# A change to a kernel

A Trainium2 kernel in raw Bass. Each change is traced through the code before it is run; then its result is given, and at the end why.

## The inputs

The reference program's inputs, by name, type and shape:

~~~text
x: float32 [3125, 256]
src: int32 [53125]
dst: int32 [53125]
edge_attr_3: float32 [53125, 3]
L0_gnn_W: float32 [256, 256]
L0_gnn_a_src: float32 [8, 32]
L0_gnn_a_dst: float32 [8, 32]
L0_gnn_edge_W: float32 [256, 3]
L0_gnn_edge_b: float32 [256]
L0_gnn_bias: float32 [256]
L1_gnn_W1l: float32 [256, 256]
L1_gnn_b1l: float32 [256]
L1_gnn_W1r: float32 [256, 256]
L1_gnn_W2l: float32 [256, 256]
L1_gnn_b2l: float32 [256]
L1_gnn_W2r: float32 [256, 256]
L1_gnn_W3l: float32 [256, 256]
L1_gnn_b3l: float32 [256]
L1_gnn_W3r: float32 [256, 256]
L2_gnn_W: float32 [256, 256]
L2_gnn_b: float32 [256]
L3_gnn_W0: float32 [256, 256]
L3_gnn_al0: float32 [4, 64]
L3_gnn_ar0: float32 [4, 64]
L3_gnn_b0: float32 [256]
L3_gnn_W1: float32 [256, 256]
L3_gnn_al1: float32 [4, 64]
L3_gnn_ar1: float32 [4, 64]
L3_gnn_b1: float32 [256]
~~~

## The kernel

This version passes the check below. Parts that the changes do not touch are left out, as marked.

~~~python
import concourse.bass as bass
from concourse import mybir
from contextlib import ExitStack
F32 = mybir.dt.float32
I32 = mybir.dt.int32
BF16 = mybir.dt.bfloat16
F16 = mybir.dt.float16
ALU = mybir.AluOpType
ACT = mybir.ActivationFunctionType
AX = mybir.AxisListType
N, E, D = 3125, 53125, 256
P = 128
FC = D // P
TILES = -(-E // P)
# ... lines 15 to 17 left out
CW = 4 * P
CHUNKS = [(0, P)] + [(lo, CW) for lo in range(P, NPAD, CW)]
NCH = len(CHUNKS)
ROW_OF = [lo // P for lo, _ in CHUNKS]
ROWS = NPAD // P
WIDE = NPAD + P
BIG = 1.0e30
EPS = 1e-5
TW = D + 16
T = 8
NG = TILES // T
SLOTS = T + 1
LAYERS = [("gat_edge", 8, D + 16), ("sum", 0, D), ("sum", 0, D), ("sum", 0, D), ("sum", 0, D),
          ("gat", 4, D + 8), ("gat", 4, D + 8)]
NL = len(LAYERS)
ATT = [l for l in range(NL) if LAYERS[l][0] != "sum"]
LN_STAGES = [0, 3, 4, 6]
ROOT_STAGES = [0, 1, 2, 3]
MEAN_LAYERS = [1, 2, 3]
DEN_STAGES = [0, 3, 5, 6]
FROM_ACT_STAGES = [3, 4, 5, 6]
LOADS = 20
LOADED = 16 * LOADS
CONSTS = 4 + 3 * 5
SUMS = [l for l in range(NL) if LAYERS[l][0] == "sum"]
STORES = [[0, 0]]
for _c in range(NCH * (NL + 1)):
# ... lines 45 to 52 stand in the diff
SUM_BUFS = 4
PENS = 3 * P + 1
TQ = TILES // 4
PARTS = 3
LANDED_BEFORE = {l: 16 * T * NG // SUM_BUFS * ATT.index(l) for l in ATT}
PACK = 4
PACKS = TILES // PACK
SPAN = 36
KEYS = ROWS * SPAN
CP = 13
NCK = PACKS // CP
CC = CP * SPAN
HQ = 5
NQ = ROWS // HQ
PIECE = HQ * CC // 2
HALVES = ((0, 13), (13, ROWS))
KEY_BUFS = 8
LO_TILES = 16
MORE_STEPS = 11
def is_last(g):
    return isinstance(g, int) and g == NG - 1
def gnn_program(nc, a, out, stop):
    last_stage = NL - 1 if stop is None else stop
    ctx = ExitStack()
    with ctx:
        def sb(name, shape, dt=F32):
            return ctx.enter_context(nc.sbuf_tensor(name, shape, dt))
# ... lines 80 to 97 left out
        ident16 = sb("ident16", [P, P], BF16)
# ... lines 99 to 107 left out
        base = sb("base", [P, NG], I32)
        last = sb("last", [1, NG], I32)
        windows = sb("windows", [1, NG], I32)
# ... lines 111 to 117 left out
        iota16 = sb("iota16", [P, KEYS], F16)
# ... lines 119 to 126 left out
        high_row = high_rows.rearrange("p (h e) -> p h e", h=2)
# ... lines 128 to 183 left out
        u, t = [part[0], part[1]], [part[2], part[3]]
        st = part[3]
        diag = rows[:, 4 * FC * CW:4 * FC * CW + CW]
        scaled_at = 4 * FC * CW + CW + 2 * 4 * D
        scaled = [rows[:, scaled_at + b * FC * CW:scaled_at + (b + 1) * FC * CW].rearrange("p (f n) -> p f n", f=FC) for b in range(2)]
        def tb(w, b):
            at = 4 * FC * CW + CW + b * 4 * w
            return rows[:, at:at + 4 * w].rearrange("p (k w) -> p k w", k=4)
        dst_by_group = rT[0:NG, 0, 0:T * P].bitcast(I32)
        in_tile = rT[0:NG, 0, T * P:T * P + T * P // 2].bitcast(BF16)
        first_of_tile = rT[0:NG, 0, 2 * T * P + 16:2 * T * P + 24].bitcast(I32)
        seg_of_tile = rT[0:TQ, 1, 0:4 * (P + 2)].bitcast(I32).rearrange("p (j w) -> p j w", j=4)
        ends_of_tile = rT[0:TQ, 0, 2 * T * P:2 * T * P + 8].rearrange("p (j k) -> p j k", j=2)
        pens_of_tile = rT[0:TQ, 1, 640:640 + 4 * PENS].rearrange("p (j w) -> p j w", j=4)
        ps = ctx.enter_context(nc.psum_tensor("ps", [P, 8, 512], F32))
        h_ps = ps[:, 0:2, 0:TW]
        enc_ps = ps[:, 4, 0:2 * D].rearrange("p (t d) -> p t d", t=2)
        chunk_ps = [ps[:, 2 * b:2 * b + 2, 0:CC] for b in range(2)]
        adj_ps = [ps[:, 2 * b:2 * b + 2, 0:HALVES[0][1] * SPAN] for b in range(4)]
        more_adj_ps = ps[:, 4:6, 0:HALVES[0][1] * SPAN]
        more_ps = ps[:, 6:8, 0:SPAN]
        alT_ps = ps[0:64, 5, 0:P]
        carry_ps = ps[0:64, 5, P:P + 2]
        edge_ps = ps[0:1, 5, 132:276]
        back_ps = ps[:, 5, 320:384]
        resc_ps = ps[:, 5, 384:384 + FC]
# ... lines 210 to 215 stand in the diff
        gat_den_ps = [ps[0:4, 2 + b, D:D + P] for b in range(2)]
        edge_den_ps = [ps[0:9, 2 + b, D:D + P] for b in range(2)]
        gat_node_ps = [ps[:, 6 + b, 0:D + 4] for b in range(2)]
        edge_node_ps = [ps[:, 6 + b, 0:TW] for b in range(2)]
        tables = {l: nc.dram_tensor(f"table{l}", (NPAD, LAYERS[l][2]), F32, kind="Internal").ap() for l in ATT}
        scores = {l: nc.dram_tensor(f"scores{l}", (NPAD, 4 * PARTS), BF16, kind="Internal").ap() for l in (5, 6)}
        in_tiles = nc.dram_tensor("in_tiles", (NG, T * P), BF16, kind="Internal").ap()
        attr_parts = nc.dram_tensor("attr_parts", (4 * PARTS * PARTS, PAD_E), BF16, kind="Internal").ap()
        w_edge_parts = nc.dram_tensor("w_edge_parts", (PARTS, 4, D), BF16, kind="Internal").ap()
        pen_ends = nc.dram_tensor("pen_ends", (2, TILES), F32, kind="Internal").ap()
        adjacency = nc.dram_tensor("adjacency", (NCK * NQ * P, HQ * CC), F16, kind="Internal").ap()
        inverse_degrees = nc.dram_tensor("inverse_degrees", (1, NPAD), F32, kind="Internal").ap()
        pen_rows = nc.dram_tensor("pen_rows", (TILES, PENS), F32, kind="Internal").ap()
        loaded = sem("loaded")
        consts = sem("consts")
        built = sem("built")
        src_landed = [sem(f"src_landed{b}") for b in range(SUM_BUFS)]
        span_landed = [sem(f"span_landed{q}") for q in range(4)]
        high_landed = [sem("high_landed0"), sem("high_landed1")]
        attr_landed = [sem("attr_landed0"), sem("attr_landed1")]
        edge_turned_ready = sem("edge_turned_ready")
        h_ready = sem("h_ready")
        prod_ready = sem("prod_ready")
        reduced = sem("reduced")
        rows_free = sem("rows_free")
        seg_landed = [sem("seg_landed0"), sem("seg_landed1")]
# ... lines 242 to 244 left out
        turned_hot_ready = sem("turned_hot_ready")
# ... lines 246 to 317 left out
        class Steps:
            def __init__(self, eng, s):
                self.eng, self.s, self.base, self.k, self.i, self.per = eng, s, 0, 0, 0, 0
# ... lines 321 to 330 left out
            def wait(self, at):
                self.eng.wait_ge(self.s, at)
# ... lines 333 to 338 left out
        def wait_alone(eng, s, value):
            eng.wait_ge(s, value)
            eng.sem_inc(passed, 1)
        def pair_loop(eng, step):
            for par in range(2):
                step(par, 0, par)
            with eng.Fori(1, NG // 2 - 1) as i:
                for par in range(2):
                    step(2 * i + par, i, par)
            for par in range(2):
                step(NG - 2 + par, NG // 2 - 1, par)
        class Turns:
            def __init__(self, eng, name):
                self.eng, self.reg = eng, eng.alloc_register(name)
                eng.reg_mov(self.reg, 0)
            def now(self):
                return self.eng.snap(self.reg, min_val=0, max_val=NL * (NG + PACKS + N // P + 1))
            def next(self):
                self.eng.reg_add(self.reg, self.reg, 1)
# ... lines 358 to 362 left out
        def further_windows(eng, count, most, body):
            n = eng.value_load(count, min_val=1, max_val=most)
            with eng.If(n > 1):
                with eng.Fori(1, n) as w:
                    body(w)
            eng.end_ifs()
        def tables_stored(eng, c):
            if c >= 0 and c // NCH in SUMS:
                eng.wait_ge(parts_ready, c - NCH + 1)
            elif c >= 0:
                eng.wait_ge(stored[c % 2], STORES[c + 1][c % 2])
        def layer_done(eng, l):
            if l in ATT:
                eng.wait_ge(added, NG * (ATT.index(l) + 1) + 1)
                eng.wait_ge(windows_done, NG * (ATT.index(l) + 1))
            else:
                eng.wait_ge(layer_added, l)
        def store_tables(sp, s):
            last = s == last_stage
            for i, (lo, n) in enumerate(CHUNKS):
                nk, b = n // P, (NCH * (s + 1) + i) % 2
                sp.wait_ge(row_out, ROWS * (s + 1) + lo // P + nk)
                w = D if last else LAYERS[s + 1][2]
                to = out if last else tables[s + 1]
                sp.dma_start(to[lo:lo + n, :].rearrange("(k p) w -> p k w", p=P), tb(w, b)[:, 0:nk, :]).then_inc(stored[b], 16)
                if not last and s + 1 in scores:
                    sp.wait_ge(split_ready, NCH * (s - 4) + i + 1)
                    sp.dma_start(scores[s + 1][lo:lo + n, :].rearrange("(k p) w -> p k w", p=P),
                                 split[:, b, 0:nk, :]).then_inc(stored[b], 16)
            if last:
                for c in (NCH * (s + 2) - 2, NCH * (s + 2) - 1):
                    tables_stored(sp, c)
        def src_rows(l, par):
            W = LAYERS[l][2]
            at = par * T * TW
            return rows[:, at:at + T * W].rearrange("p (t w) -> p t w", t=T)
        def rows_landed(eng, l, par, h):
            eng.wait_ge(src_landed[par], LANDED_BEFORE[l] + (h + 1) * 16 * T)
# ... lines 401 to 408 stand in the diff
                step(g, g // SUM_BUFS, g % SUM_BUFS)
                if chain:
                    chain.flat()
            for g in range(SUM_BUFS):
                alone(g)
            body = 2 * SUM_BUFS
            with eng.Fori(0, NG // body - 1) as i:
                if chain:
                    chain.enter(i, 2 * per)
                for j in range(body):
                    step(body * i + SUM_BUFS + j, 2 * i + 1 + j // SUM_BUFS, j % SUM_BUFS)
                if chain:
                    chain.leave(NG // body - 1)
# ... lines 422 to 428 stand in the diff
            return j % 2, 2 * h + j // 2
        def edge_pe(pe, l, turns, sum_turns):
            mm = nc.tensor.matmul
            H = 8
            TH = T * H
            HS = H * SLOTS
            pe.wait_ge(row_out, ROWS * (l + 1))
            pe.wait_ge(aside, ASIDE + 16)
            def encode(m, j, h, q):
                par, turn = pair_of(j, h)
                if q == 0:
                    pe.wait_ge(attr_landed[par], 16 * (turn + 1))
                if not (q == 0 and isinstance(m, int) and m == 0):
                    pe.wait_ge(enc_copied, 4 * m + q)
                for i in range(2):
                    k = 2 * q + i
                    ins = mm(enc_ps[:, i, :], attr[:, par, k * P:(k + 1) * P], w_enc[:, :], start=True, stop=True)
                ins.then_inc(enc_ready, 1)
            def spread(m, j, h, q):
                par, turn = pair_of(j, h)
                if q == 0:
                    pe.wait_ge(edge_turned_ready, m + 1)
                pe.wait_ge(span_landed[q], 32 * (m + 1))
                if not (q == 0 and isinstance(m, int) and m == 0):
                    pe.wait_ge(prod_ready, 4 * m + q)
                for i in range(2):
                    k = 2 * q + i
                    ins = mm(ps[:, i, 0:TW], edge_turned[:, par, k, :], spans[:, k, :], start=True, stop=True)
                ins.then_inc(h_ready, 1)
            def turn_scores(n):
                if not (isinstance(n, int) and n == 0):
# ... lines 460 to 462 left out
            def edges(n):
                wait_alone(pe, scans_ready, n + 1)
                for j, ends in ((0, fwd[0:TH + 1, P - 1:P]), (1, bwd[0:TH + 1, 0:1])):
                    ins = mm(edge_ps[:, j * HS:(j + 1) * HS], ends, edge_perm[:, j, :, :].rearrange("p h s -> p (h s)"),
                             start=True, stop=True)
                ins.then_inc(last_ready, 1)
            def carries(n):
                wait_alone(pe, carry_ready, n + 1)
                for j in range(2):
                    ins = mm(carry_ps[0:TH, j:j + 1], carry_th[:, j, 0:TH], one[:, :], start=True, stop=True)
# ... lines 473 to 476 left out
            def rescales(n, b):
                wait_alone(pe, ex_ready, n + 1)
                for f in range(FC):
                    ins = mm(resc_ps[:, f:f + 1], head_of[H][:, f, :], resc_h[b % 2][0:H, :], start=True, stop=True)
                ins.then_inc(resc_ready, 1)
            def sum_tiles(par, b, ks):
                for k in ks:
                    ins = mm(edge_node_ps[par], edge_hot[par][:, k, :], src_rows(l, b)[:, k, 0:TW],
# ... lines 485 to 495 left out
            def turn_sums(g, b):
                par = b % 2
                pe.wait_ge(node_copied, g + 1)
                if not (isinstance(g, int) and g == 0):
# ... lines 500 to 556 left out
        def adjacency_pe(pe):
            mm = nc.tensor.matmul
            pe.wait_ge(row_out, ROWS)
            for j in range(PACKS):
                if j >= 4:
                    pe.wait_ge(adj_copied, 2 * (j - 3))
                for k in range(PACK):
# ... lines 564 to 568 left out
                    for h, (at, end) in enumerate(HALVES):
                        ins = mm(adj_ps[j % 4][:, h, 0:(end - at) * SPAN], lo, hot[:, at * SPAN:end * SPAN],
# ... lines 571 to 573 left out
        def sum_pe(pe, l, turns, sum_turns):
            mm = nc.tensor.matmul
            pe.wait_ge(row_out, ROWS * (l + 1))
            for c in range(NCK):
                if c > 1:
                    pe.wait_ge(window_added, PACKS * (l - 1) + CP * (c - 1))
                for q in range(NQ):
# ... lines 581 to 583 left out
                    for i in range(HQ):
                        t = HQ * q + i
                        for f in range(FC):
                            for k in range(PARTS):
                                ins = mm(chunk_ps[c % 2][:, f, :], xp[k][:, t, f * P:(f + 1) * P], ring[q][:, i, :],
                                         start=t == 0 and k == 0, stop=t == ROWS - 1 and k == PARTS - 1)
                    ins.then_inc(piece_used, 1)
            def window(w):
                pe.wait_ge(more_ready, turns.now() + 1)
                for k in range(PACK):
                    for h, (at, end) in enumerate(HALVES):
                        ins = mm(more_adj_ps[:, h, 0:(end - at) * SPAN], more_lo_hot[:, k, :], more_key_hot[:, k, at * SPAN:end * SPAN],
# ... lines 596 to 599 left out
                for t in range(ROWS):
                    for f in range(FC):
                        for k in range(PARTS):
                            ins = mm(more_ps[:, f, :], xp[k][:, t, f * P:(f + 1) * P], of_tile[:, t, :],
# ... lines 604 to 608 left out
        def gat_pe(pe, l, turns, sum_turns):
            mm = nc.tensor.matmul
            H = 4
            TH = T * H
            ag, gl = NG * ATT.index(l), NG * (l - 5)
            pe.wait_ge(row_out, ROWS * (l + 1))
            def spread_scores(n, j, h):
                par = j % 2
                pe.wait_ge(turned_hot_ready, gl + n + 1)
                pe.wait_ge(near_copied, gl + n + 1)
                for k in range(T):
                    for part in range(PARTS):
                        ins = mm(er_ps[:, k * H:(k + 1) * H], turned_hot[:, par, k, :],
# ... lines 622 to 626 left out
            def edges(n):
                wait_alone(pe, scans_ready, ag + n + 1)
                for j, ends in ((0, fwd[0:TH + 1, P - 1:P]), (1, bwd[0:TH + 1, 0:1])):
                    ins = mm(edge_ps[:, j * H * SLOTS:(j + 1) * H * SLOTS], ends,
                             perm[:, j, :, :].rearrange("p h s -> p (h s)"), start=True, stop=True)
                ins.then_inc(last_ready, 1)
            def carries(n):
                wait_alone(pe, carry_ready, ag + n + 1)
                for j in range(2):
                    ins = mm(carry_ps[0:TH, j:j + 1], carry_th[:, j, 0:TH], one[:, :], start=True, stop=True)
# ... lines 637 to 640 left out
            def rescales(n, par):
                if not (isinstance(n, int) and n == 0):
                    pe.wait_ge(rescaled, ag + n)
                wait_alone(pe, ex_ready, ag + n + 1)
                for f in range(FC):
                    ins = mm(gat_resc_ps[:, f:f + 1], head_of[H][:, f, :], resc_h[par][0:H, :], start=True, stop=True)
                ins.then_inc(resc_ready, 1)
            def sum_tiles(par, b, ks):
                for k in ks:
                    ins = mm(gat_node_ps[par], gat_hot[par][:, k, :], src_rows(l, b)[:, k, 0:D + H],
                             start=k == 0, stop=k == T - 1)
                return ins
            def sums(g, b, half, ks):
                if ks[0] == 0:
                    pe.wait_ge(onehot_ready, ag + g + 1)
                pe.wait_ge(msg_ready, 2 * (ag + g) + half + 1)
                return sum_tiles(b % 2, b, ks)
            def turned(par):
                for f in range(FC):
                    nc.tensor.transpose(gat_ps[par][:, f * P:(f + 1) * P], gat_sums[:, par, f * P:(f + 1) * P], ident[:, :])
                return nc.tensor.transpose(gat_den_ps[par], gat_sums[:, par, D:D + H], ident[:, :])
            def turn_sums(g, b):
                par = b % 2
                pe.wait_ge(node_copied, ag + g + 1)
                pe.wait_ge(windows_done, ag + g - 1)
                turned(par).then_inc(sum_ready, 1)
                def window(w):
                    pe.wait_ge(more_ready, turns.now() + 1)
                    sum_tiles(par, b, range(T)).then_inc(more_nodes, 1)
                    pe.wait_ge(more_copied, sum_turns.now() + 1)
                    turned(par).then_inc(more_summed, 1)
# ... lines 672 to 694 stand in the diff
                if j > 1:
                    pe.wait_ge(near_held, 4 * (l - 5) + j - 1)
                for w in range(4 * PARTS):
                    ins = mm(near_ps[j % 2][:, w // 4, w % 4, :], near_of_tile[:, j, :].rearrange("p (n w) -> p n w", w=4 * PARTS)[:, :, w],
                             ident16[0:TQ, 0:TQ], start=True, stop=True)
                ins.then_inc(near_turned, 1)
            pe.wait_ge(near_held, 4 * (l - 4))
            spread_scores(0, 0, 0)
            turn_scores(0)
            edges(0)
            carries(0)
            turn_back(0)
            spread_scores(1, 1, 0)
            rescales(0, 0)
            gat_loop(pe, step)
        def node_pe(pe, s):
            mm = nc.tensor.matmul
            cb, rb = NCH * (s + 1), ROWS * (s + 1)
            last = s == last_stage
            root = s in ROOT_STAGES and not last
            w = D if last else LAYERS[s + 1][2]
            if s >= 0:
                layer_done(pe, s)
            if s in LN_STAGES:
                lb = NCH * LN_STAGES.index(s)
            def source(i):
# ... lines 721 to 726 left out
            def factors(i):
# ... lines 728 to 732 left out
                elif i > 0:
                    pe.wait_ge(to_act, NCH * FROM_ACT_STAGES.index(s) + i)
                if s == 3:
                    ins = mm(ps[:, 0, 0:n], deg_row[:, :], den[0:9, lo:lo + n], start=True, stop=True)
                else:
                    H = LAYERS[s][1]
                    pe.wait_ge(inv_ready, NCH * ATT.index(s) + i + 1)
                    for f in range(FC):
                        ins = mm(ps[:, f, 0:n], head_of[H][:, f, :], inv[0:H, i % 2, 0:n], start=True, stop=True)
                ins.then_inc(den_bc, 1)
            def mean(i):
                n = CHUNKS[i][1]
                pe.wait_ge(v_ready, lb + i + 1)
                for f in range(FC):
                    ins = mm(ps[:, 3, 0:n], mean_w[:, :], u[i % 2][:, f, 0:n], start=f == 0, stop=f == 1)
                ins.then_inc(mean_ready, 1)
            def variance(i):
# ... lines 750 to 753 left out
                for k in range(n // P):
                    for f in range(FC):
                        ins = mm(ps[:, 2, k:k + 1], t[i % 2][:, f, k * P:(k + 1) * P], mean_w[:, 0:1],
                                 start=f == 0, stop=f == 1)
                ins.then_inc(var_ready, 1)
            def spread_rstd(i):
                n = CHUNKS[i][1]
                pe.wait_ge(diag_ready, lb + i + 1)
                mm(ps[:, 2, 0:n], mean_w[:, :], diag[:, 0:n], start=True, stop=True).then_inc(rstd_ready, 1)
            def roots(i):
                n = CHUNKS[i][1]
                if i > 0:
                    pe.wait_ge(root_held, NCH * ROOT_STAGES.index(s) + i)
                wr = w_root[s + 1] if s < 3 else w_table[4]
                x = source(i)
                for f in range(FC):
                    for k in range(FC):
                        ins = mm(ps[:, 4 + f, 0:n], wr[:, k, f * P:(f + 1) * P], x[:, k, :], start=k == 0, stop=k == 1)
# ... lines 772 to 780 left out
            def table_row(x, k, into):
# ... lines 782 to 784 left out
                else:
                    for f in range(FC):
                        ins = mm(into, x[:, f, k * P:(k + 1) * P], w_table[s + 1][:, f, 0:w],
# ... lines 788 to 814 left out
        def edge_act(act, l):
            H = 8
            TH = T * H
            def hot(g, par, half):
                if half == 0:
                    if isinstance(g, int) and g == 0:
# ... lines 821 to 831 left out
            def encoded(m, q):
                at = 4 * m + q
                act.wait_ge(enc_ready, at + 1)
                if not (isinstance(at, int) and at < 2):
# ... lines 836 to 883 left out
        def gat_act(act, l):
            H = 4
            TH = T * H
            ag, gl = NG * ATT.index(l), NG * (l - 5)
# ... lines 888 to 902 left out
            def near_group(n, par):
                if not (isinstance(n, int) and n < 2):
                    act.wait_ge(er_ready, gl + n - 1)
# ... lines 906 to 936 left out
        def node_act(act, s):
# ... lines 938 to 940 left out
            if s in LN_STAGES:
                lb = NCH * LN_STAGES.index(s)
            if s in FROM_ACT_STAGES:
                fb = NCH * FROM_ACT_STAGES.index(s)
# ... lines 945 to 965 left out
            def roots_out(i):
                lo, n = CHUNKS[i]
                if s in ROOT_STAGES and not last:
                    act.wait_ge(root_ready, NCH * ROOT_STAGES.index(s) + i + 1)
# ... lines 970 to 1005 left out
        def edge_dve(dve, l, ch, turns, sum_turns):
# ... lines 1007 to 1012 left out
            def turned_hots(x, j, h):
                par, turn = pair_of(j, h)
                dve.wait_ge(high_landed[par], 16 * (turn + 1))
                V.tensor_scalar(edge_turned[:, par, :, :].rearrange("p t e -> p (t e)"), high_row[:, par, :], rank[:, 0:1],
# ... lines 1017 to 1022 left out
            def reductions(m, q):
                if q == 0 and not (isinstance(m, int) and m == 0):
# ... lines 1025 to 1033 left out
            def scans(n, j, h):
                par, turn = pair_of(j, h)
                tables_landed(dve, l, par, turn)
                dve.wait_ge(alT_ready, n + 1)
                aT, pn = alT_ps[0:TH, :], pens[0:TH, par, 0:P + 1]
                V.tensor_tensor_scan(fwd[0:TH, :], pn[:, 0:P], aT, -BIG, ALU.add, ALU.max)
                V.tensor_tensor_scan(bwd[0:TH, ::-1], pn[:, 1:P + 1][:, ::-1], aT[:, ::-1], -BIG, ALU.add,
                                     ALU.max).then_inc(scans_ready, 1)
# ... lines 1042 to 1107 left out
            def step(g, h, j):
# ... lines 1109 to 1114 left out
                if not (isinstance(g, int) and g == 0):
# ... lines 1116 to 1123 left out
                if n is not None:
                    scans(n, *of_n)
# ... lines 1126 to 1155 left out
            scans(0, 0, 0)
# ... lines 1157 to 1166 left out
            add_group(NG - 1, 1)
        def adjacency_dve(dve):
# ... lines 1169 to 1176 left out
            for t in range(TILES):
# ... lines 1178 to 1181 left out
                V.tensor_scalar(key_hot[t % KEY_BUFS], iota16[:, :], key[:, t:t + 1], None, ALU.is_equal).then_inc(key_made, 1)
        def sum_dve(dve, l, turns, sum_turns, more_turns):
# ... lines 1184 to 1216 left out
            def window(w):
# ... lines 1218 to 1229 left out
                turn, back, keys = more_at[:, 2:3], more_at[:, 3:4], more_at[:, 4:8]
                early_by, late_by = more_at[:, 8:12], more_at[:, 12:16]
                then(V.tensor_tensor(turn, of_w, more_before[:, bass.ds(j, 1)], ALU.subtract))
                then(V.tensor_scalar(back, turn, -float(SPAN), None, ALU.mult))
# ... lines 1234 to 1239 left out
                then(V.scalar_tensor_tensor(at_of, turn, float(SPAN), pack[:, bass.ds(j, 1)], ALU.mult, ALU.add))
                for k in range(PACK):
                    V.tensor_scalar(more_key_hot[:, k, :], iota16[:, :], keys[:, k:k + 1], None, ALU.is_equal)
                V.tensor_tensor(more_lo_hot, iota[:, 0:P].unsqueeze(1).broadcast_to([P, PACK, P]),
                                lo_of[:, bass.ds(j * PACK, PACK)].unsqueeze(2).broadcast_to([P, PACK, P]), ALU.is_equal).then_inc(more_ready, 1)
                at = V.value_load(at_of[0:1, :], min_val=0, max_val=N)
                dve.wait_ge(more_nodes, sum_turns.now() + 1)
                for h, (lo, hi) in enumerate(HALVES):
                    ins = V.tensor_copy(more_adj[:, lo * SPAN:hi * SPAN], more_adj_ps[:, h, 0:(hi - lo) * SPAN])
                ins.then_inc(more_copied, 1)
                sum_turns.next()
                dve.wait_ge(more_summed, turns.now() + 1)
                win = acc[:, :, bass.ds(at, SPAN)]
                if mean:
                    then(V.tensor_tensor(weighed[0], more_ps, norm[:, bass.ds(at, SPAN)].unsqueeze(1).broadcast_to([P, FC, SPAN]), ALU.mult))
                else:
                    then(V.tensor_copy(weighed[0], more_ps))
                assert steps[0] == MORE_STEPS
                V.tensor_tensor(win, win, weighed[0], ALU.add).then_inc(more_added, 1)
                dve.wait_ge(more_added, turns.now() + 1)
                turns.next()
                more_turns.next()
            further_windows(dve, more_total[0:1, 0:1], PACKS, window)
            dve.sem_inc(layer_added, 1)
        def gat_dve(dve, l, ch, turns, sum_turns):
            V = nc.vector
            H = 4
            TH = T * H
            HS = H * SLOTS
            ag, gl = NG * ATT.index(l), NG * (l - 5)
            node_reg = dve.alloc_register(f"node{l}")
# ... lines 1271 to 1277 stand in the diff
                rows_landed(dve, l, b, h)
# ... lines 1279 to 1285 stand in the diff
                V.tensor_tensor_scan(bwd[0:TH, ::-1], pn[:, 1:P + 1][:, ::-1], aT[:, ::-1], -BIG, ALU.add,
                                     ALU.max).then_inc(scans_ready, 1)
            def carry(n, par):
                dve.wait_ge(last_ready, ag + n + 1)
                pr = gat_pen_row[0:1, par * 2 * HS:(par + 1) * 2 * HS]
                V.tensor_tensor_scan(carry_row[0:1, 0:HS], pr[:, 0:HS], edge_ps[:, 0:HS], -BIG, ALU.add, ALU.max)
                ch.then(V.tensor_tensor_scan(carry_row[0:1, HS:2 * HS][:, ::-1], pr[:, HS:2 * HS][:, ::-1],
                                             edge_ps[:, HS:2 * HS][:, ::-1], -BIG, ALU.add, ALU.max))
                V.tensor_copy(perm[TH:TH + 1, 0, :, 0:1],
                              carry_row[0:1, 0:HS].rearrange("o (h s) -> o h s", h=H)[:, :, T:SLOTS])
                into = carry_row[0:1, 0:2 * (HS + 1)].rearrange("o (j x) -> o j x", j=2)[:, :, 0:HS]
                V.tensor_copy(carry_th[:, :, 0:TH].rearrange("o j (t h) -> o j h t", h=H),
                              into.rearrange("o j (h s) -> o j h s", h=H)[:, :, :, 0:T]).then_inc(carry_ready, 1)
            def maxima(n, par):
                dve.wait_ge(scans_ready, ag + n + 1)
                ch.then(V.tensor_tensor(gat_max_ps, fwd[0:TH, :], bwd[0:TH, :], ALU.max))
                dve.wait_ge(carryT_ready, ag + n + 1)
                for j, into in ((0, gat_max_ps), (1, segmax[0:TH, :])):
                    ch.then(V.scalar_tensor_tensor(into, pens[0:TH, par, P + 1 + j * P:2 * P + 1 + j * P],
                                                   carry_ps[0:TH, j:j + 1], gat_max_ps, ALU.add, ALU.max))
                V.tensor_tensor(shifted[0:TH, :], alT_ps[0:TH, :], segmax[0:TH, :], ALU.subtract)
                V.tensor_scalar(rescale[0:H, :], carry_ps[0:H, 0:1], segmax[0:H, 0:1], 0.0, ALU.subtract,
                                ALU.min).then_inc(shift_ready, 1)
                dve.sem_inc(seg_free, 1)
            def messages(g, b, half):
                if half == 0:
                    dve.wait_ge(ex_ready, ag + g + 1)
# ... lines 1313 to 1330 left out
                dve.wait_ge(added, ag + g + 1)
                dve.wait_ge(rescaled, ag + g + 1)
                dve.wait_ge(sum_ready, ag + g + 1)
                add_window(node, par).then_inc(added, 1)
                def window(w):
                    for k in range(T):
                        ins = V.tensor_scalar(gat_hot[par][:, k, :], iota[:, bass.ds(w * P, P)],
                                              local[:, bass.ds(g * T + k, 1)], None, ALU.is_equal)
                    ins.then_inc(more_ready, 1)
                    start = V.value_load(base[0:1, bass.ds(g, 1)], min_val=0, max_val=N)
                    dve.reg_mov(node_reg, start + w * P)
                    dve.wait_ge(more_nodes, sum_turns.now() + 1)
                    V.tensor_copy(gat_sums[:, par, :], gat_node_ps[par]).then_inc(more_copied, 1)
                    sum_turns.next()
                    dve.wait_ge(more_summed, turns.now() + 1)
                    add_window(V.snap(node_reg, min_val=0, max_val=N), par).then_inc(more_added, 1)
                    dve.wait_ge(more_added, turns.now() + 1)
                    turns.next()
                further_windows(dve, windows[0:1, bass.ds(g, 1)], T, window)
                dve.sem_inc(windows_done, 1)
                dve.sem_inc(rows_free, 1)
            def step(g, h, j):
                n = None if is_last(g) else g + 1
                b, hn = next_group(j, h, 1)
                if n is not None:
                    edge_scores(n, b, hn)
                messages(g, j, 0)
# ... lines 1358 to 1364 stand in the diff
                if n is not None:
                    carry(n, b % 2)
                rescale_node(g, j % 2)
                if n is not None:
                    maxima(n, b % 2)
            edge_row = perm[TH:TH + 1, :, :, :]
            V.memset(fwd[TH:TH + 1, :], 1.0)
            V.memset(bwd[TH:TH + 1, :], 1.0)
            ch.then(V.memset(edge_row, 0.0))
            ch.then(V.memset(edge_row[:, 0, :, 0:1], -BIG))
# ... lines 1375 to 1381 stand in the diff
            ch.flat()
            gat_loop(dve, step, ch, GAT_STEPS)
            add_group(NG - 1, 1)
        def node_dve(dve, s, ch):
            V = nc.vector
            rb = ROWS * (s + 1)
            last = s == last_stage
            layer_done(dve, s)
            rows_of = slice(0, 9 if s == 0 else LAYERS[s][1])
            if s in LN_STAGES:
                lb = NCH * LN_STAGES.index(s)
            if s in FROM_ACT_STAGES:
                fb = NCH * FROM_ACT_STAGES.index(s)
            def both(x):
                return x.unsqueeze(1).broadcast_to([P, FC, x.shape[-1]])
            def reciprocals(i):
                if s not in ATT or i >= NCH:
                    return
                lo, n = CHUNKS[i]
                x = inv[rows_of, i % 2, 0:n]
                if s == 0 and i > 1:
                    dve.wait_ge(deg_held[i % 2], 16 * (i // 2))
                ch.then(V.tensor_scalar(x, den[rows_of, lo:lo + n], floor[rows_of, :] if s == 0 else 1e-30, None, ALU.max))
                V.reciprocal(x, x).then_inc(inv_ready, 1)
            def inputs(i):
                if i >= NCH:
                    return
# ... lines 1409 to 1412 left out
                if s in DEN_STAGES:
                    dve.wait_ge(den_bc, NCH * DEN_STAGES.index(s) + i + 1)
                if s in ATT:
# ... lines 1416 to 1471 left out
            if s in ATT + [3, 4]:
# ... lines 1473 to 1501 left out
            if not last:
                if s + 1 in ATT:
# ... lines 1504 to 1507 left out
        def _(sp):
# ... lines 1509 to 1523 left out
            load(base[:, :], a["base_row"].partition_broadcast(P))
            load(last[:, :], a["last_row"])
            load(pack[:, :], a["pack_row"].partition_broadcast(P))
            load(last_of_pack[:, :], a["last_pack_row"].partition_broadcast(P))
# ... lines 1528 to 1538 left out
            sp.dma_start(in_tiles[:, :], in_tile).then_inc(aside, 16)
# ... lines 1540 to 1557 left out
            def inverses_out():
# ... lines 1559 to 1563 left out
                sp.dma_start(norm[:, :], inverse_degrees[0:1, :].partition_broadcast(P)).then_inc(norm_loaded, 16)
# ... lines 1565 to 1575 left out
            def high_of(x, par):
                sp.dma_start(high_row[:, par, :], in_tiles[bass.ds(x, 1), :].partition_broadcast(P)).then_inc(high_landed[par], 16)
            def edge_tables(x, h, par):
                early = isinstance(x, int) and x < 2
                if isinstance(x, int) and x == 0:
                    high_of(0, 0)
                    high_of(1, 1)
                elif not is_last(x):
                    sp.wait_ge(edge_turned_ready, x)
                    high_of(x + 1, 1 - par)
                if not early:
                    sp.wait_ge(enc_ready, 4 * x - 4)
                sp.dma_start(attr[:, par, :], attr_parts[:, bass.ds(x * T * P, T * P)]).then_inc(attr_landed[par], 16)
                for q in range(4):
                    if not (early and x == 0):
                        sp.wait_ge(h_ready, 4 * x + q - 3)
                    for k in (2 * q, 2 * q + 1):
                        node = sp.value_load(tile_base[0:1, bass.ds(x * T + k, 1)], min_val=0, max_val=NPAD - P)
                        sp.dma_start(spans[:, k, :], tables[0][bass.ds(node, P), :]).then_inc(span_landed[q], 16)
                sp.wait_ge(seg_free, x + 1)
                sp.dma_start(pens[0:T * 8, par, :], pen_rows[bass.ds(x * T, T), :].unsqueeze(1).broadcast_to([T, 8, PENS])
                             ).then_inc(seg_landed[par], 16)
                for j in range(2):
                    at = (2 * par + j) * 8 * SLOTS
                    sp.dma_start(edge_pen_row[0:1, at:at + 8 * SLOTS].rearrange("o (h s) -> o h s", h=8)[:, :, 1 - j:SLOTS - j],
                                 pen_ends[j:j + 1, bass.ds(x * T, T)].unsqueeze(1).broadcast_to([1, 8, T])
                                 ).then_inc(seg_landed[par], 16)
            for l in ATT:
                if l >= n_edge_layers:
                    break
                kind, H, _ = LAYERS[l]
                def seg(g, h, par, l=l, H=H):
                    sp.wait_ge(seg_free, NG * ATT.index(l) + g + 1)
                    sp.dma_start(pens[0:T * H, par, :],
                                 pen_rows[bass.ds(g * T, T), :].unsqueeze(1).broadcast_to([T, H, PENS])).then_inc(seg_landed[par], 16)
                    for j in range(2):
                        at = (2 * par + j) * H * SLOTS
# ... lines 1613 to 1619 stand in the diff
                    pair_loop(sp, edge_tables)
                    inverses_out()
                    for m in SUMS:
                        if m <= last_stage:
                            load_adjacency(m)
# ... lines 1625 to 1636 stand in the diff
        def _(pool):
            one_left = Steps(pool, consts)
            one_left.then(nc.gpsimd.memset(ident[:, :], 0.0))
            one_left.then(nc.gpsimd.affine_select(out=ident[:, :], in_=ident[:, :], compare_op=ALU.not_equal, fill=1.0,
                                                  base=0, pattern=[[-1, P]], channel_multiplier=1))
            one_left.then(nc.gpsimd.iota(iota[:, :], pattern=[[1, T * P]], base=0, channel_multiplier=0,
                                         allow_small_or_imprecise_dtypes=True))
            one_left.then(nc.gpsimd.iota(rank[:, :], pattern=[[0, 1]], base=0, channel_multiplier=1,
                                         allow_small_or_imprecise_dtypes=True))
            def band(x, pattern, base, mult, width, base2=None):
                one_left.then(nc.gpsimd.memset(x, 1.0))
                one_left.then(nc.gpsimd.affine_select(out=x, in_=x, compare_op=ALU.is_ge, fill=0.0,
                                                      base=base, pattern=pattern, channel_multiplier=mult))
                one_left.then(nc.gpsimd.affine_select(out=x, in_=x, compare_op=ALU.is_ge, fill=0.0, base=width - 1 - base,
                                                      pattern=[[-s, n] for s, n in pattern], channel_multiplier=-mult))
            for H in (8, 4):
                band(head_of[H][:, :, :], [[P, FC], [1, P]], 0, -(D // H), D // H)
                band(head_col[H][:, :, :], [[P, FC], [-(D // H), H]], 0, 1, D // H)
            band(deg_row[:, :], [[0, P]], -8, 1, 1)
            assert one_left.k == CONSTS
            pool.sem_inc(seg_free, 2)
            pool.wait_ge(loaded, LOADED)
            splitting = Steps(pool, split_step)
            def split_rows(l):
                for i, (lo, n) in enumerate(CHUNKS):
                    nk, b, at = n // P, (NCH * l + i) % 2, lo // P
                    wait_alone(pool, row_out, ROWS * l + at + nk)
# ... lines 1664 to 1680 left out
            for l in range(n_edge_layers):
                kind = LAYERS[l][0]
                if kind == "sum":
                    split_rows(l)
                    continue
                ag = NG * ATT.index(l)
                if kind == "gat":
# ... lines 1688 to 1690 left out
                if kind == "gat":
# ... lines 1692 to 1695 left out
                for g in range(NG):
                    par = g % SUM_BUFS
                    if kind == "gat" and g == 2:
# ... lines 1699 to 1701 left out
                    for k in range(T):
                        if kind == "gat" and g > 0 and k == T // 2:
                            wait_alone(pool, er_ready, NG * (l - 5) + g)
# ... lines 1705 to 1708 left out
                        if rests(kind, g, k):
                            wait_alone(pool, src_landed[par], LANDED_BEFORE[l] + g // SUM_BUFS * 16 * T + 16 * (k + 1))
        @block.tensor
        def _(pe):
            mm = nc.tensor.matmul
            pe.wait_ge(consts, CONSTS)
            def score_weights(n, cols, m):
                for k in range(FC):
                    ins = mm(ps[:, m, 0:cols] if n == 0 else ps[:, 1 + n, m * cols:(m + 1) * cols],
# ... lines 1718 to 1736 left out
            for l in range(n_edge_layers):
                {"gat": gat_pe, "sum": sum_pe, "gat_edge": edge_pe}[LAYERS[l][0]](pe, l, turns, sum_turns)
                node_pe(pe, l)
        @block.scalar
        def _(act):
# ... lines 1742 to 1746 left out
            for l in range(n_edge_layers):
                if LAYERS[l][0] == "gat_edge":
                    edge_act(act, l)
                elif LAYERS[l][0] == "gat":
# ... lines 1751 to 1753 left out
        def _(dve):
# ... lines 1755 to 1787 left out
            V.tensor_tensor(by_group(local), by_group(dst_idx), base[:, :].unsqueeze(2).broadcast_to([P, NG, T]), ALU.subtract)
# ... lines 1789 to 1792 left out
            V.tensor_copy(iota16[:, :], iota[:, 0:KEYS])
# ... lines 1794 to 1812 left out
            V.tensor_tensor(of_tile(in_tile), of_tile(dst_by_group), first_of_tile.unsqueeze(2).broadcast_to([NG, T, P]), ALU.subtract)
# ... lines 1814 to 1827 left out
            V.tensor_copy(ident16[:, :], ident[:, :])
# ... lines 1829 to 1845 left out
            for l in range(n_edge_layers):
# ... lines 1847 to 1849 left out
                elif LAYERS[l][0] == "gat":
# ... lines 1851 to 1859 left out
def lay_out(x, src, dst, edge_attr_3, **w):
# ... lines 1861 to 1873 left out
    o["dst_groups"] = dst_p[1:-1].reshape(NG, T * P)
    seg = np.stack([dst_p[t * P:t * P + P + 2] for t in range(TILES)])
    o["dst_seg"] = seg
# ... lines 1877 to 1895 left out
def kernel(**inputs):
# ... lines 1897 to 1902 left out
    for name in INS:
        arr = np.ascontiguousarray(o[name])
        arrays[f"in_{name}"] = arr
        args[name] = nc.dram_tensor(f"in_{name}", arr.shape, mybir.dt.from_np(arr.dtype), kind="ExternalInput").ap()
    out = nc.dram_tensor("out_x", (NPAD, D), F32, kind="ExternalOutput").ap()
# ... lines 1908 to 1910 left out
~~~

## The check

Each version is built for the chip and then run in the instruction-level simulator with its race detector on. The run must end, and the outputs must be finite and agree with the reference within bounds. A version can fail by a data race, a semaphore race, a deadlock, NaN or inf, wrong values, a read of memory that it has not written, or a refusal by the build. The simulator fills memory that was never written with NaN and refuses most reads of bytes that still belong to an earlier tile.

## Change 1, to the kernel above

~~~diff
--- before.py
+++ after.py
@@ -45,8 +45,8 @@
     _l = _c // NCH
     _in_hbm = 0 if _l in SUMS else 32 if _l in (5, 6) else 16
     STORES.append([v + _in_hbm * (b == _c % 2) for b, v in enumerate(STORES[-1])])
-SEG_BEFORE = {0: 0, 5: 24 * NG, 6: 56 * NG}
-SEG_LOADS = {0: 48, 5: 64, 6: 64}
+SEG_BEFORE = {l: 24 * NG * ATT.index(l) for l in ATT}
+SEG_LOADS = 48
 ATTR = 4 * PAD_E // P
 HEAD = D // 8 + 1
 ASIDE = 16 * (4 + 3 * 4)
@@ -210,6 +210,7 @@
         er_ps = ps[:, 4, 0:4 * T]
         near_ps = [ps[:, 3 * b:3 * b + 3, 0:4 * TQ].rearrange("p c (w q) -> p c w q", w=4) for b in range(2)]
         gat_resc_ps = ps[:, 0, 0:FC]
+        idle_ps = [ps[:, 6 + b, D + 4:512] for b in range(2)]
         gat_ex_ps = [ps[:, 1, b * 4 * T:(b + 1) * 4 * T].rearrange("p (t h) -> p t h", t=T) for b in range(2)]
         gat_max_ps = ps[0:32, 1, 128:256]
         gat_ps = [ps[:, 2 + b, 0:D] for b in range(2)]
@@ -401,8 +402,6 @@
         def rests(kind, g, k):
             if kind == "gat_edge":
                 return k % 4 == 3
-            if kind == "gat":
-                return k % 8 == 7
             return False
         def gat_loop(eng, step, chain=None, per=0):
             def alone(g):
@@ -422,7 +421,7 @@
             for g in range(NG - body, NG):
                 alone(g)
         def tables_landed(eng, l, par, h):
-            eng.wait_ge(seg_landed[par], SEG_BEFORE[l] + SEG_LOADS[l] * (h + 1))
+            eng.wait_ge(seg_landed[par], SEG_BEFORE[l] + SEG_LOADS * (h + 1))
         def next_group(j, h, ahead):
             return (j + ahead) % SUM_BUFS, h + (j + ahead) // SUM_BUFS
         def pair_of(j, h):
@@ -672,23 +671,32 @@
                     turns.next()
                     sum_turns.next()
                 further_windows(pe, windows[0:1, bass.ds(g, 1)], T, window)
+            def keep_warm(k, par):
+                for _ in range(k):
+                    mm(idle_ps[par], ident16[:, :], iota16[:, 0:252], start=True, stop=True)
             def step(g, h, j):
                 n = None if is_last(g) else g + 1
                 if n is not None:
+                    keep_warm(3, (j + 1) % 2)
                     turn_scores(n)
                 sums(g, j, 0, range(0, 4))
                 if n is not None:
+                    keep_warm(3, (j + 1) % 2)
                     edges(n)
                     if not is_last(n):
+                        keep_warm(5, (j + 1) % 2)
                         spread_scores(n + 1, *next_group(j, h, 2))
                 sums(g, j, 1, range(4, 6))
                 if n is not None:
+                    keep_warm(3, (j + 1) % 2)
                     carries(n)
                 sum_tiles(j % 2, j, range(6, 8)).then_inc(node_ready, 1)
                 if n is not None:
+                    keep_warm(5, (j + 1) % 2)
                     turn_back(n)
                 turn_sums(g, j)
                 if n is not None:
+                    keep_warm(3, (j + 1) % 2)
                     rescales(n, (j + 1) % 2)
             pe.wait_ge(near_gathered, 64 * (l - 4))
             for j in range(4):
@@ -1271,7 +1279,7 @@
             grid = lambda x: x[:, 0:TH].rearrange("p (t h) -> p t h", h=H)
             def turned_hots(n, j, h):
                 par, turn = pair_of(j, h)
-                tables_landed(dve, l, par, turn)
+                dve.wait_ge(high_landed[par], 16 * (NG // 2 * ATT.index(l) + turn + 1))
                 V.tensor_scalar(turned_hot[:, par, :, :].rearrange("p t e -> p (t e)"), high_row[:, par, :], rank[:, 0:1],
                                 None, ALU.is_equal).then_inc(turned_hot_ready, 1)
             def edge_scores(n, b, h):
@@ -1279,7 +1287,9 @@
                 dve.wait_ge(er_ready, gl + n + 1)
                 ch.then(V.tensor_tensor(grid(al), er_ps.rearrange("p (t h) -> p t h", h=H), src_rows(l, b)[:, :, D:D + H], ALU.add))
                 V.scalar_tensor_tensor(al3[:, 0:TH], al[:, 0:TH], 0.2, al[:, 0:TH], ALU.mult, ALU.max).then_inc(al_ready, 1)
-            def scans(n, par):
+            def scans(n, j, h):
+                par, turn = pair_of(j, h)
+                tables_landed(dve, l, par, turn)
                 dve.wait_ge(alT_ready, ag + n + 1)
                 aT, pn = alT_ps[0:TH, :], pens[0:TH, par, 0:P + 1]
                 V.tensor_tensor_scan(fwd[0:TH, :], pn[:, 0:P], aT, -BIG, ALU.add, ALU.max)
@@ -1358,7 +1368,7 @@
                 if not (isinstance(g, int) and g == 0):
                     add_group(g - 1, (j - 1) % 2)
                 if n is not None:
-                    scans(n, b % 2)
+                    scans(n, b, hn)
                     if not is_last(n):
                         turned_hots(n + 1, *next_group(j, h, 2))
                 messages(g, j, 1)
@@ -1375,7 +1385,7 @@
             ch.then(V.memset(edge_row[:, 1, :, T:SLOTS], -BIG))
             turned_hots(0, 0, 0)
             edge_scores(0, 0, 0)
-            scans(0, 0)
+            scans(0, 0, 0)
             carry(0, 0)
             maxima(0, 0)
             turned_hots(1, 1, 0)
@@ -1613,7 +1623,13 @@
                         sp.dma_start(gat_pen_row[0:1, at:at + H * SLOTS].rearrange("o (h s) -> o h s", h=H)[:, :, 1 - j:SLOTS - j],
                                      pen_ends[j:j + 1, bass.ds(g * T, T)].unsqueeze(1)
                                      .broadcast_to([1, H, T])).then_inc(seg_landed[par], 16)
-                    sp.dma_start(high_row[:, par, :], in_tiles[bass.ds(g, 1), :].partition_broadcast(P)).then_inc(seg_landed[par], 16)
+                def high(g, par, gl=NG * (l - 5)):
+                    if isinstance(g, int) and g < 2:
+                        if gl > 0:
+                            sp.wait_ge(turned_hot_ready, gl)
+                    else:
+                        sp.wait_ge(turned_hot_ready, gl + g - 1)
+                    high_of(g, par)
                 if l == 0:
                     store_tables(sp, -1)
                     store_adjacency()
@@ -1625,12 +1641,15 @@
                 else:
                     if l == 5:
                         sp.wait_ge(layer_added, len(SUMS))
+                    high(0, 0)
+                    high(1, 1)
                     seg(0, 0, 0)
-                    seg(1, 0, 1)
                     store_tables(sp, l - 1)
                     with sp.Fori(1, NG // 2) as i:
                         for par in range(2):
-                            seg(2 * i + par, i, par)
+                            high(2 * i + par, par)
+                            seg(2 * i + par - 1, i, 1 - par)
+                    seg(NG - 1, NG // 2 - 1, 1)
             if last_stage >= 4:
                 store_tables(sp, last_stage)
         @block.gpsimd
~~~

### Trace

1. The hunks, in order.
- `SEG_BEFORE`/`SEG_LOADS`: 48 per group in every layer, for `seg_landed`.
- `idle_ps`: banks 6 and 7, columns 260:512.
- `rests`: the "gat" case goes, so Pool no longer waits on `src_landed` after k = 7.
- `tables_landed`: the constant form.
- `gat_pe.step`: `keep_warm` matmuls of `ident16` and `iota16` into `idle_ps`.
- `turned_hots` (gat): waits on `high_landed` instead of `seg_landed`.
- `scans` (gat): takes (n, j, h) and waits in `tables_landed`; two call sites change.
- SP: the `high_row` load leaves `seg` and becomes `high` on `high_landed`.
- SP loop: order is high(0), high(1), seg(0), stores, then high(2i+par) with seg(2i+par-1), then seg(NG-1).

2. Constants. E = 53125 gives TILES = 416 and NG = 52. ATT = [0, 5, 6]. `seg` issues one `pens` DMA and two `gat_pen_row` DMAs, 3 × 16 = 48. Each parity has 26 groups per layer, 26 × 48 = 1248 = 24 × 52. The bases are 0, 1248 and 2496. The old base 56·NG for layer 6 counted 64 per group in layer 5; the new one counts 48. The edge layer also issues 16 + 2·16. Counts agree.

3. Base of `high_landed`. In layer 0, x = 0 issues high_of(0,0) and high_of(1,1). Then x = 1..50 issues x + 1 with parity 1 - par, and x = 51 is last and issues none. That is groups 0..51, 26 per parity, 416 per semaphore. The gat wait is `16 * (NG // 2 * ATT.index(l) + turn + 1)`: 432 for group 0 of layer 5, 848 for group 0 of layer 6. Layer 5 adds high(0), high(1), and i = 1..25 with both parities, again 26 each. Exact.

4. Can `high(g)` overwrite `high_row[par]` while DVE still reads group g-2? The wait is `turned_hot_ready >= gl + g - 1`. After turned_hots(0..g-2) the count is gl + g - 1. For g = 2 it is gl + 1, group 0 done; for g = 51 it is gl + 50, group 49 done. DVE calls groups 0 and 1 in the prologue and g+2 for g = 0..49, in all 52. For layer 6, g < 2 waits for 52, so groups 50 and 51 of layer 5 are both read. For layer 5 gl = 0 and there is no such wait, but `sp.wait_ge(layer_added, len(SUMS))` stands before it, and DVE increments that after the sum layers, beyond the edge layer's reads. The same waits keep one load in flight per `high_landed` semaphore: turned_hots(g) itself waited for the full 16 of its load, so no mixed increments meet a wait.

5. Do the moved `pens` reads have a wait? In the gat code `scans(n, j, h)` calls `tables_landed` before reading `pens`; `carry` reads `gat_pen_row` and `maxima` reads `pens` after it on DVE. The prologue passes (0,0,0): parity 0, turn 0. In step g, `b, hn` are those of n = g+1: with j = 3, b = 0 and hn = h+1, so `pair_of` gives turn 2(h+1), group 4(h+1) halved. Right. On the writing side, `seg` still waits `seg_free >= NG*index + g + 1`; with the initial 2, that is maxima(g-2). Since maxima(g-2) follows scans(g-2), which saw all 48, three later DMAs cannot mix with the three earlier ones.

6. Parity in the SP loop: i = 1 gives high(2,0), seg(1, 1, 1), high(3,1), seg(2, 1, 0). i = 25 gives high(50,0), seg(49, .., 1), high(51,1), seg(50, .., 0). Then seg(51, .., 1). Every group appears once, with parity g % 2; `h` is not used in the printed waits of `seg`.

7. Can SP and DVE block each other? High(g) needs turned_hots(g-2), made in DVE step g-4. Seg(g-1) needs maxima(g-3), also step g-4. High(g+1) needs turned_hots(g-1) in step g-3, which comes after scans(g-2) there; seg(g-2) was issued before high(g), and high(g-1) too. Seg(g) needs maxima(g-2) in step g-3. First trips: DVE needs high(0), seg(0) and high(1), all issued before the loop; step 0 needs seg(1), behind high(2), which waits only for turned_hots(0). Last: scans(51) in step 50 needs seg(51), which waits for maxima(49) in step 48. Before layer 6, high(0) waits for 52 turned hots of layer 5, all of whose loads SP has already issued; seg(0) waits for 105, met by maxima(50). No cycle.

8. Is `turned_hot[par]` still protected? turned_hots(g+2) in step g overwrites what spread_scores(g) read. DVE's edge_scores(g+1) in the same step waited `er_ready >= gl + g + 2`, later than spread_scores(g). Closed without the old `seg_landed` wait.

9. `keep_warm` operands. `idle_ps` has 512 - 260 = 252 fp32 columns, and `iota16[:, 0:252]` matches; KEYS = ROWS·36 is larger. Output is inside one bank. The stationary is BF16, the moving F16, both 2 bytes. The passing `mm(chunk_ps..., xp[k]..., ring[q]...)` has operands whose declarations are left out, so it cannot settle the mixture; the Trainium skill names no ban on it. `iota16` is written at DVE setup; DVE later reads it for `key_hot`, whose completion feeds the adjacency matmuls on PE, long before gat. `ident16` is already a PE operand in the `near_turned` matmuls. Values are finite.

10. Does `start=True` damage the accumulation in `gat_node_ps`? The Trainium skill's PSUM page says the first-matmul flag clears the written bits of the whole 2 KiB bank. Group g accumulates in bank 6 + g%2 over k = 0..3, 4..5, 6..7 across step g. All the `keep_warm` calls in step g use `(j + 1) % 2`, the other bank; j = g mod 4, so parity agrees with g. The window rerun inside `turn_sums` uses `par` with no idle matmul within it. The open group keeps its bits.

11. Does an idle write collide with a reader of the other bank? The bank rule covers disjoint columns too. In step g the other bank holds group g-1. Its copy is awaited by `pe.wait_ge(node_copied, ag + g + 1)` in turn_sums of step g-1, and a window copy by `more_copied`, both before step g. The final `keep_warm(3)` of step g still uses the bank of g-1, not the one just copied. In step 0, bank 7 may have served the table rows; `pe.wait_ge(row_out, ROWS * (l + 1))` stands at the start of `gat_pe`. Later layer work on PE follows in order.

12. Removed rest. Pool's wait for the eight gathers of group g is gone. Consumers do not rest on it: DVE's `rows_landed(dve, l, b, h)` waits for the full 128·(h+1) above the base, and PE sums wait `msg_ready`. Four buffers have four semaphores. Reuse depends on a buffer-free wait in lines left out around 1697 to 1708; the hunk leaves them alone, and DVE still increments `rows_free` after each group's window. The printed `er_ready` wait at k = 4 also bounds Pool. Four groups are 32 gathers of 128 rows, 4096 row pairs over 16 engines; the ring's capacity in gathers is not printed, a small residual doubt.

13. Weighing. No printed fault survives. The riskiest new access is the unguarded idle matmul into a bank that another engine reads; it closes with `pe.wait_ge(node_copied, ag + g + 1)` in the step before. Residual doubts are the mixed 16-bit operands and Pool running further ahead. The forecast is a pass.

Verdict before the run: it passes the check (chance of passing: 84 in 100).

### Result

The version passed the check. It also gave the right result on a Trainium2 chip.

## Why change 1 passed

A near version failed with a data race:

~~~text
PsumBankConflict: PSUM bank conflict (core 0): DVE READ(ps) and the earlier PE WRITE(ps) both use PSUM bank 0, partitions 0-31, and nothing orders them: the earlier instruction is PE instruction #8263 and engine DVE is only synchronized with PE instructions through #8225.
Prior Instruction I-17154 :  PE Matmult out=[dt.float32@ps_set+128:[[4096, 128], [1, 384]]] in=[dt.float16@iota16_set:[[900, 128], [1, 384]], dt.bfloat16@ident16_set:[[128, 128], [1, 128]]] start_tensor_calc=True stop_tensor_calc=True tile_size=(128, 128) tile_position=(0, 0) 
[cut]
~~~

From that version to this one:

~~~diff
--- before.py
+++ after.py
@@ -211,5 +211,5 @@
         near_ps = [ps[:, 3 * b:3 * b + 3, 0:4 * TQ].rearrange("p c (w q) -> p c w q", w=4) for b in range(2)]
         gat_resc_ps = ps[:, 0, 0:FC]
-        idle_ps = ps[:, 0, 128:512]
+        idle_ps = [ps[:, 6 + b, D + 4:512] for b in range(2)]
         gat_ex_ps = [ps[:, 1, b * 4 * T:(b + 1) * 4 * T].rearrange("p (t h) -> p t h", t=T) for b in range(2)]
         gat_max_ps = ps[0:32, 1, 128:256]
@@ -672,30 +672,30 @@
                     sum_turns.next()
                 further_windows(pe, windows[0:1, bass.ds(g, 1)], T, window)
-            def keep_warm(k):
+            def keep_warm(k, par):
                 for _ in range(k):
-                    mm(idle_ps, ident16[:, :], iota16[:, 0:384], start=True, stop=True)
+                    mm(idle_ps[par], ident16[:, :], iota16[:, 0:252], start=True, stop=True)
             def step(g, h, j):
                 n = None if is_last(g) else g + 1
                 if n is not None:
-                    keep_warm(2)
+                    keep_warm(3, (j + 1) % 2)
                     turn_scores(n)
                 sums(g, j, 0, range(0, 4))
                 if n is not None:
-                    keep_warm(2)
+                    keep_warm(3, (j + 1) % 2)
                     edges(n)
                     if not is_last(n):
-                        keep_warm(3)
+                        keep_warm(5, (j + 1) % 2)
                         spread_scores(n + 1, *next_group(j, h, 2))
                 sums(g, j, 1, range(4, 6))
                 if n is not None:
-                    keep_warm(2)
+                    keep_warm(3, (j + 1) % 2)
                     carries(n)
                 sum_tiles(j % 2, j, range(6, 8)).then_inc(node_ready, 1)
                 if n is not None:
-                    keep_warm(3)
+                    keep_warm(5, (j + 1) % 2)
                     turn_back(n)
                 turn_sums(g, j)
                 if n is not None:
-                    keep_warm(2)
+                    keep_warm(3, (j + 1) % 2)
                     rescales(n, (j + 1) % 2)
             pe.wait_ge(near_gathered, 64 * (l - 4))
~~~

The place most easily broken is `keep_warm`: its matmuls increment no semaphore, so a reader of their bank learns that they have finished only from the increment of a later PE instruction. The PSUM page sets the rule: two engines must not touch one bank and quadrant at the same time, even at disjoint columns.

In step g they write `idle_ps[(j + 1) % 2]`, the bank of groups g-1 and g+1. Group g accumulates in the other bank, so `start=True` cannot clear its bits. Group g-1 has been copied out: `pe.wait_ge(node_copied, ag + g + 1)` stood in `turn_sums` one step earlier, called there with g-1 as its `g`, and `more_copied` covers extra windows. The next reader of that bank waits on group g+1's sums, queued later on PE, whose matmuls complete in program order.

The near version had `idle_ps = ps[:, 0, 128:512]`, in the bank of `gat_resc_ps = ps[:, 0, 0:FC]`. Its message shows the idle matmul (output at +128, 384 columns) as PE #8263, with DVE synchronized only through PE #8225, and a DVE read of bank 0. The reader is likely the rescale factors: `rescales` ends with `resc_ready`, and the next step's idle matmuls follow with no wait for that read. The message does not name the operand read. The line `idle_ps = [ps[:, 6 + b, D + 4:512] for b in range(2)]` moves the idle matmuls out of bank 0 and so removes the overlap.

The moved loads keep exact counts: 48 per group on `seg_landed`, 16 on `high_landed`.

The trace in hindsight. The forecast was right. Steps 10 and 11 decided it: opposite bank parity, and `node_copied` one step earlier. The recounts hold: 26 × 48 = 1248, waits of 432 and 848, 252 columns, and 105 met by `maxima(50)` of layer 5. Step 9 left the BF16 and F16 mixture open; the build and both runs accept it, and the near message prints that same pair. Step 12 leaned on left-out lines for buffer reuse and on an unprinted ring capacity; the simulator and the chip run show no failure from dropping the `src_landed` wait, without giving the capacity. Step 11 could have said why bank 0, holding `gat_resc_ps`, would have been unsafe.

To carry over. When matmuls with no semaphore of their own are added to fill PE time, check for each call that no other engine can still be reading any column of the target bank and that no accumulation group is open there.
